# A change to a kernel

A Trainium2 kernel in Tile. Each change is traced through the code before it is run; then its result is given, and at the end why.

## The inputs

The reference program's inputs, by name, type and shape:

~~~text
x: float32 [6250, 256]
src: int32 [100000]
dst: int32 [100000]
edge_weight: float32 [100000]
L0_gnn_W: float32 [256, 256]
L0_gnn_b: float32 [256]
L0_mix_Wq: float32 [256, 256]
L0_mix_Wkv: float32 [512, 256]
L0_mix_Wproj: float32 [256, 256]
L0_mix_bproj: float32 [256]
L0_ffn_router_w: float32 [32, 256]
L0_ffn_router_b: float32 [32]
L0_ffn_W1: float32 [32, 256, 64]
L0_ffn_b1: float32 [32, 64]
L0_ffn_W2: float32 [32, 64, 256]
L0_ffn_b2: float32 [32, 256]
L1_gnn_W: float32 [256, 256]
L1_gnn_a_l: float32 [1, 4, 64]
L1_gnn_a_r: float32 [1, 4, 64]
L1_mix_kln_weight: float32 [8, 1, 32]
L1_mix_kln_bias: float32 [8, 1, 32]
L1_mix_vln_weight: float32 [8, 1, 32]
L1_mix_vln_bias: float32 [8, 1, 32]
L1_ffn_gate_w: float32 [256, 16]
L1_ffn_gate_b: float32 [16]
L1_ffn_w1: float32 [16, 256, 512]
L1_ffn_b1: float32 [16, 512]
L1_ffn_w2: float32 [16, 512, 256]
L1_ffn_b2: float32 [16, 256]
L1_ffn_gamma: float32 [256]
L1_ffn_beta: float32 [256]
~~~

## The kernel

This version passes the check below. Parts that the changes do not touch are left out, as marked.

~~~python
from contextlib import ExitStack
import concourse.bass as bass
import concourse.tile as tile
from concourse import mybir
from concourse.bass import ds
from concourse._compat import with_exitstack
F32 = mybir.dt.float32
I32 = mybir.dt.int32
U32 = mybir.dt.uint32
AF = mybir.ActivationFunctionType
OP = mybir.AluOpType
AX = mybir.AxisListType
PSUM = bass.MemoryType.PSUM
DVE = mybir.EngineType.DVE
PE = mybir.EngineType.PE
SP = mybir.EngineType.SP
P = 128
N = 6250
C = 256
E = 100000
NT = 49
LAST = N - (NT - 1) * P
CH = 7
EC = 782
GS = 256
NG = (E + NT * (GS - 1)) // GS
ES = NG * GS // P
NW = (E + GS - 1) // GS
# ... lines 29 to 34 stand in the diff
    return LAST if t == NT - 1 else P
@with_exitstack
def gps_kernel(ctx, tc, x, src, dst, edge_weight, g0_W, g0_b, m0_WqT, m0_WkvT, m0_WpT, m0_bp,
               f0_rwT, f0_rb, f0_W1, f0_b1, f0_W2, f0_b2, g1_W, g1_al, g1_ar,
               m1_kw, m1_kb, m1_vw, m1_vb, f1_gw, f1_gb, f1_w1, f1_b1, f1_w2, f1_b2,
               f1_gamma, f1_beta, out):
    nc = tc.nc
    cst = ctx.enter_context(tc.tile_pool(name="cst", bufs=1))
    iota = cst.tile([P, P], F32, name="iota")
    nc.gpsimd.iota(iota, pattern=[[1, P]], base=0, channel_multiplier=0,
                   allow_small_or_imprecise_dtypes=True)
    pcol = cst.tile([P, 1], F32, name="pcol")
    nc.gpsimd.iota(pcol, pattern=[[1, 1]], base=0, channel_multiplier=1,
                   allow_small_or_imprecise_dtypes=True)
    ident = cst.tile([P, P], F32, name="ident")
    nc.vector.tensor_scalar(ident, iota, pcol, None, op0=OP.is_equal)
    before = cst.tile([P, P], F32, name="before")
    nc.vector.tensor_scalar(before, iota, pcol, None, op0=OP.is_gt)
    ones = cst.tile([P, P], F32, name="ones")
    nc.vector.memset(ones, 1.0)
    eps = cst.tile([P, 1], F32, name="eps")
    nc.vector.memset(eps, LN_EPS)
    xs = cst.tile([P, NT, C], F32, name="xs")
    nc.vector.memset(xs[:, NT - 1, :], 0.0)
    def load_x():
# ... lines 60 to 62 left out
        nc.sync.dma_start(xs[:LAST, NT - 1, :], x[(NT - 1) * P:N, :])
    zero = cst.tile([P, 4 * C], F32, name="zero")
    nc.vector.memset(zero, 0.0)
    def weight(pool, w, name):
        t = pool.tile([P, w.shape[0] // P, w.shape[1]], F32, name=name)
        nc.sync.dma_start(t, w.rearrange("(c p) o -> p c o", p=P))
        return t
    def row(pool, b, name):
        n = b.shape[-1]
        t = pool.tile([1, n], F32, name=name)
        nc.sync.dma_start(t, bass.AP(tensor=b.tensor, offset=b.offset, ap=[[n, 1], [1, n]]))
        return t
    def spread(pool, b, name):
        t = pool.tile([P, C], F32, name=name)
        nc.sync.dma_start(t, bass.AP(tensor=b.tensor, offset=b.offset, ap=[[0, P], [1, C]]))
        return t
    def layernorm(pool, src_t, out_t, n):
        st = pool.tile([P, CH, 6], F32, name="ln_st")
# ... lines 81 to 83 left out
        for i in range(n):
            nc.vector.bn_stats(st[:, i, :], src_t[:, i, :])
            nc.vector.bn_aggr(mv[:, i, :], st[:, i, :])
        nc.scalar.activation(sd[:, :n], mv[:, :n, 1], AF.Sqrt, bias=eps)
        nc.vector.reciprocal(rs[:, :n], sd[:, :n])
        for i in range(n):
            nc.vector.tensor_scalar(out_t[:, i, :], src_t[:, i, :], mv[:, i, 0:1], rs[:, i:i + 1],
                                    op0=OP.subtract, op1=OP.mult)
    def transposed(pool, pps, t, name):
        p = pps.tile([P, 2, P], F32, name="tr")
        for c in range(2):
            nc.tensor.transpose(p[:, c, :], t[:, c * P:(c + 1) * P], ident)
        s = pool.tile([P, 2, P], F32, name=name)
        nc.scalar.copy(s, p)
        return s
    def affine(p, aT, w, brow):
        for c in range(2):
            nc.tensor.matmul(p, aT[:, c, :], w[:, c, :], start=c == 0, stop=False)
        nc.tensor.matmul(p, ones[0:1, :], brow, start=False, stop=True)
    def slots(pool, tmp, pps, bk, ncol, nb, gs, pad):
        cnt = pool.tile([P, nb], F32, name="s_cnt")
        for b in range(nb):
            eq = tmp.tile([P, ncol], F32, name="s_eq")
            nc.vector.tensor_scalar(eq, bk, float(b), None, op0=OP.is_equal, op1=OP.add,
# ... lines 108 to 110 left out
        nc.tensor.matmul(pp[:, 1, :], ones, cnt, start=True, stop=True)
        gi = pool.tile([P, 2, nb], I32, name="s_gi")
        nc.vector.tensor_scalar(gi[:, 0, :], pp[:, 1, :], float(gs - 1), None, op0=OP.add)
# ... lines 114 to 118 left out
        nc.vector.tensor_tensor_scan(gend, gn, gn, 0.0, op0=OP.add, op1=OP.bypass)
# ... lines 120 to 122 left out
        nc.vector.scalar_tensor_tensor(base[:, :nb], gbeg, float(gs), pp[:, 0, :],
                                       op0=OP.mult, op1=OP.add)
        nc.vector.tensor_scalar(base[:, :nb], base[:, :nb], -1.0, None, op0=OP.add)
        nc.vector.memset(base[:, nb:], float((pad or 0) - 1))
        pos = pool.tile([P, ncol], F32, name="s_pos")
        nc.vector.memset(pos, 0.0)
        for b in range(nb if pad is None else nb + 1):
            eq = tmp.tile([P, ncol], F32, name="s_eq")
            nc.vector.tensor_scalar(eq, bk, float(b), None, op0=OP.is_equal)
            sc = tmp.tile([P, ncol], F32, name="s_sc")
            nc.vector.tensor_tensor_scan(sc, eq, eq, 0.0, op0=OP.add, op1=OP.bypass)
            nc.vector.scalar_tensor_tensor(sc, sc, base[:, b:b + 1], eq, op0=OP.add, op1=OP.mult)
            nc.vector.tensor_add(pos, pos, sc)
        return pos, gbeg, gend
    def owners(pool, gend, nb, ng):
        gi = pool.tile([1, ng], F32, name="o_gi")
        nc.gpsimd.iota(gi, pattern=[[1, ng]], base=0, channel_multiplier=0,
                       allow_small_or_imprecise_dtypes=True)
        own = pool.tile([1, ng], F32, name="o_own")
        nc.vector.memset(own, 0.0)
        for b in range(nb - 1):
            nc.vector.scalar_tensor_tensor(own, gi, gend[0:1, b:b + 1], own,
                                           op0=OP.is_ge, op1=OP.add)
        return own
    def edge_sort(pool, tmp, pps):
# ... lines 148 to 154 left out
        ki = edges(dst, I32, NT * P)
        nc.vector.tensor_scalar(rec[:, :, 1], ki, float(NT * P - 1), None, op0=OP.min)
        hi = tmp.tile([P, EC], I32, name="e_int")
# ... lines 158 to 160 left out
        nc.vector.tensor_copy(rec[:, :, 0], edges(src, I32, 0))
        nc.vector.tensor_copy(rec[:, :, 2], edges(edge_weight, F32, 0.0))
        pos, _, _ = slots(pool, tmp, pps, bk, EC, NT, 1, E)
        tr = pool.tile([P, EC], I32, name="u_row")
        nc.vector.tensor_copy(tr, pos)
        table = tc.dram_tile([P * EC, 3], F32, name="u_table")
        for c in range(EC):
            st = nc.gpsimd.indirect_dma_start(
                out=table, out_offset=bass.IndirectOffsetOnAxis(ap=tr[:, c:c + 1], axis=0),
                in_=rec[:, c, :], in_offset=None)
            tc.declare_no_dep(st.ins, group="u_table", reason="every edge has a row of its own")
            tc.add_to_no_dep_group("u_table", st.ins)
        back = pool.tile([P, EC, 3], F32, name="u_back")
        nc.sync.dma_start(back, table.rearrange("(p c) w -> p c w", c=EC))
        for k, t in enumerate(sw):
            o = tmp.tile([P, EC], I32 if k < 2 else F32, name=f"u_o{k}")
            nc.vector.tensor_copy(o, back[:, :, k])
            nc.sync.dma_start(t.rearrange("(p c) -> p c", c=EC), o)
    def windows(pool, pps, key, shift, low, own, by, words):
        key = key[:NW * GS].rearrange("(w s) -> w s", s=GS)
        nb = NW // P
        rest = NW - nb * P
        kb = pool.tile([P, 3, nb + 1], I32, name="kb")
# ... lines 184 to 186 left out
        for k, (w0, s) in enumerate(((0, 0), (0, GS - 1), (1, 0))):
            n = NW - w0
            with nc.allow_non_contiguous_dma(reason="a word of each window"):
                nc.sync.dma_start(kb[:, k, :nb], key[w0:w0 + nb * P, s:s + 1].rearrange(
                    "(b p) o -> p (b o)", p=P))
                nc.sync.dma_start(kb[:n - nb * P, k, nb:], key[w0 + nb * P:NW, s:s + 1])
        ti = pool.tile([P, 3, nb + 1], I32, name="ti")
        nc.vector.tensor_scalar(ti, kb, shift, None, op0=OP.arith_shift_right)
        tf = pool.tile([P, 3, nb + 1], F32, name="tf")
        nc.vector.tensor_scalar(tf, ti, float(low), None, op0=OP.subtract)
        cd = pool.tile([P, 2, nb + 1], F32, name="cd")
        nc.vector.tensor_sub(cd, tf[:, 1:3, :], tf[:, 0:2, :])
        nc.vector.tensor_scalar(cd[:, 0, :], cd[:, 0, :], 1.0, None, op0=OP.add)
        nc.vector.tensor_scalar(cd[:, 1, :], cd[:, 1, :], -1.0, None, op0=OP.add)
        pw = pps.tile([P, 2, nb + 1], F32, name="pw")
        nc.tensor.matmul(pw[:, 0, :], before, cd[:, 0, :], start=True, stop=True)
        nc.tensor.matmul(pw[:, 1, :], ones, cd[:, 0, :], start=True, stop=True)
        tot = pool.tile([P, 2, nb + 1], F32, name="tot")
        nc.vector.tensor_copy(tot[:, 0, :], pw[:, 1, :])
        nc.vector.tensor_tensor_scan(tot[:, 1, :], tot[:, 0, :], tot[:, 0, :], 0.0,
                                     op0=OP.add, op1=OP.bypass)
# ... lines 208 to 212 left out
        nc.gpsimd.iota(gi, pattern=[[1, GP]], base=0, channel_multiplier=0,
                       allow_small_or_imprecise_dtypes=True)
        gc = pool.tile([P, GP // P], F32, name="gc")
        nc.gpsimd.iota(gc, pattern=[[P, GP // P]], base=0, channel_multiplier=1,
# ... lines 217 to 226 left out
        wb = pps.tile([P, GP // P, 2], F32, name="wb")
        for g in range(GP // P):
            for b in range(nb + 1):
                nc.tensor.matmul(wb[:, g, :], cmp[:, b, g * P:(g + 1) * P], od[:, :, b],
                                 start=b == 0, stop=False)
            nc.tensor.matmul(wb[:, g, :], ones[0:1, :], first, start=False, stop=True)
        wi = pool.tile([P, GP // P], I32, name="wi")
        nc.vector.tensor_scalar(wi, wb[:, :, 0], float(NW - 1), None, op0=OP.min)
        nt = pool.tile([P, GP // P], F32, name="nt")
        nc.vector.tensor_add(nt, wb[:, :, 1], gc)
        nc.vector.tensor_scalar(nt, nt, float(P), None, op0=OP.mult)
# ... lines 238 to 241 left out
        nc.vector.scalar_tensor_tensor(orow, wr, tf[0:1, 0, 0:1], gi[0:1, :], op0=OP.add, op1=OP.add)
        nc.vector.tensor_scalar(orow[:, :NG], orow[:, :NG], float(NT - 1), None, op0=OP.min)
        for t, n in zip(own, by):
            nc.vector.tensor_scalar(t, orow[:, :NG], float(n), None, op0=OP.mult)
        for g in range(GP // P):
            ts = slice(2 * g * P, min(2 * (g + 1) * P, ES))
            n = (ts.stop - ts.start) // 2
            def put(val, out):
                tp = pps.tile([P, 2, P], F32, name="tp", bufs=2)
                for j in range(2):
# ... lines 252 to 264 stand in the diff
        return v
    def expert_slots(name, ne, nk):
        ns = (N * nk + ne * (P - 1)) // P
        xs_d = tc.dram_tile([ns * P, C], F32, name=name + "_xs")
        ys_d = tc.dram_tile([ns * P, C], F32, name=name + "_ys")
        for j in range(0, ns, 4):
            n = min(4, ns - j)
# ... lines 272 to 278 stand in the diff
        val = [pool.tile([P, GS], F32, name=f"val{k}") for k in range(2)]
        nc.vector.tensor_copy(val[0], raw[0])
        nc.vector.tensor_scalar(val[1], raw[1], nt, None, op0=OP.subtract)
# ... lines 282 to 299 stand in the diff
        for t, a, pad in ((si, src, NT * P - 1), (di, dst, 0)):
            nc.vector.memset(t[rows_ // 32 * 32:, :], pad)
            nc.scalar.dma_start(t[:rows_, :], a[0:rows_ * SC].rearrange("(p c) -> p c", c=SC))
            nc.scalar.dma_start(t[rows_:rows_ + 1, :E - rows_ * SC],
                                a[rows_ * SC:E].rearrange("(o c) -> o c", o=1))
        nc.vector.tensor_scalar(si, si, LB, TAG, op0=OP.logical_shift_left, op1=OP.bitwise_or)
        key = tmp.tile([P, SC], F32, name="o_x")
        nc.vector.tensor_tensor(key.bitcast(I32), si, di, op=OP.bitwise_or)
        pint = pool.tile([P, 1], I32, name="o_p")
        nc.vector.tensor_copy(pint, pcol)
        bit = pool.tile([P, 8], I32, name="o_bit")
        for i in range(8):
            nc.vector.tensor_scalar(bit[:, i:i + 1], pint, i, 1, op0=OP.arith_shift_right,
                                    op1=OP.bitwise_and)
        sg = pool.tile([P, 8], F32, name="o_sg")
        nc.vector.tensor_scalar(sg, bit, -2.0, 1.0, op0=OP.mult, op1=OP.add)
# ... lines 316 to 318 left out
        def signed(x, i):
            y = tmp.tile([P, SC], F32, name="o_x")
            nc.vector.tensor_scalar(y, x, ch[:, i:i + 1], None, op0=OP.mult)
# ... lines 322 to 325 left out
        def step(x, h, flip=False, psum=False):
            y = tmp.tile([P, SC], F32, name="o_x")
            (a, b), (c, d) = halves(x, h), halves(y, h)
            if psum:
                e = pool.tile([P, SC // 2], F32, name="o_z").rearrange("p (n h) -> p n h", h=h)
                nc.scalar.copy(e, b)
# ... lines 332 to 339 left out
        def turned(x):
            p = pps.tile([P, SC], F32, name="o_t")
            for b in range(SC // P):
                s = slice(b * P, (b + 1) * P)
                nc.tensor.transpose(p[:, s], x[:, s], ident)
# ... lines 345 to 348 left out
            for j in reversed(range(k)):
                x = step(x, 1 << j)
        for k in range(7):
            x = turned(signed(x, k + 1))
            for j in reversed(range(k + 1)):
                x = step(x, 1 << j, psum=j == k)
            x = turned(x)
            for j in reversed(range(10)):
# ... lines 357 to 364 stand in the diff
    full = (P - 1) * EC
    with tc.tile_pool(name="c0", bufs=1) as cp, tc.tile_pool(name="c0p", bufs=1, space=PSUM) as cps:
        da = cp.tile([P, EC], I32, name="da")
        db = cp.tile([P, EC], I32, name="db")
        nc.vector.memset(da[P - 32:, :], 0)
        nc.vector.memset(db[P - 32:, :], N)
        nc.sync.dma_start(da[:P - 1, :], dst[0:full].rearrange("(p c) -> p c", c=EC))
        nc.sync.dma_start(da[P - 1:P, :E - 1 - full], dst[full:E - 1].rearrange("(o c) -> o c", o=1))
        nc.scalar.dma_start(db[:P - 1, :], dst[1:full + 1].rearrange("(p c) -> p c", c=EC))
        nc.scalar.dma_start(db[P - 1:P, :E - 1 - full], dst[full + 1:E].rearrange("(o c) -> o c", o=1))
        padi = cp.tile([1, 2, P * EC - E], I32, name="padi")
# ... lines 376 to 386 left out
        nc.vector.scalar_tensor_tensor(down, da, 0.0, db, op0=OP.add, op1=OP.is_gt, accum_out=nd)
        np_ = cps.tile([P, 1], F32, name="np")
        nc.tensor.matmul(np_, ones, nd, start=True, stop=True)
        ndi = cst.tile([1, 1], I32, name="ndi")
        nc.vector.tensor_copy(ndi, np_[0:1, :])
# ... lines 392 to 394 left out
    with tc.If(falls[0] > 0):
        with tc.tile_pool(name="u0", bufs=1) as up, tc.tile_pool(name="u0t", bufs=2) as ut, \
                tc.tile_pool(name="u0p", bufs=1, space=PSUM) as ups:
            edge_sort(up, ut, ups)
    with tc.tile_pool(name="l0", bufs=1) as lp:
        lo0 = lp.tile([P, ES], F32, name="lo0")
        wt0 = lp.tile([P, ES], F32, name="wt0")
        idx0 = lp.tile([P, ES], I32, name="idx0")
        agg = lp.tile([P, NT * C], F32, name="agg")
        xnT = lp.tile([P, 2, NT * P], F32, name="xnT")
        wq = weight(lp, m0_WqT, "wq")
        wkv = weight(lp, m0_WkvT, "wkv")
        wp = weight(lp, m0_WpT, "wp")
        bp = row(lp, m0_bp, "bp")
        with tc.tile_pool(name="w0", bufs=1) as wpl, tc.tile_pool(name="x0w", bufs=2) as xw, \
                tc.tile_pool(name="w0p", bufs=1, space=PSUM) as wps, \
                tc.tile_pool(name="x0p", bufs=2, space=PSUM) as xps:
            w0 = weight(wpl, g0_W, "w0")
            b0 = spread(wpl, g0_b, "b0")
            windows(wpl, wps, sw[1], 7, 0, [own0], [C], words0)
            for t0 in range(0, NT, CH):
                xn = agg[:, t0 * C:(t0 + CH) * C].rearrange("p (t c) -> p t c", c=C)
                layernorm(xw, xs[:, t0:t0 + CH, :], xn, CH)
                for i in range(CH):
                    t = t0 + i
                    r = rows(t)
                    p = xps.tile([P, 2, P], F32, name="tr")
                    for c in range(2):
                        nc.tensor.transpose(p[:, c, :], xn[:, i, c * P:(c + 1) * P], ident)
                    xT = xnT[:, :, t * P:(t + 1) * P]
                    nc.scalar.copy(xT, p)
# ... lines 426 to 429 left out
                    nc.scalar.copy(y, pr)
                    nc.sync.dma_start(xw_d[t * P:t * P + r, :], y[:r, :])
                nc.vector.tensor_copy(xn, b0[:, None, :].to_broadcast([P, CH, C]))
        with tc.tile_pool(name="g0w", bufs=4) as gw, \
                tc.tile_pool(name="g0p", bufs=2, space=PSUM) as gps:
            def linear_attention():
                with tc.tile_pool(name="m0", bufs=1) as mp, tc.tile_pool(name="m0w", bufs=2) as mw:
# ... lines 437 to 441 left out
                    def elu1(o, p, shape):
                        lo = mw.tile(shape, F32, name="elu_lo")
                        nc.vector.tensor_scalar(lo, p, 0.0, None, op0=OP.min)
                        ex = mw.tile(shape, F32, name="elu_ex")
                        nc.scalar.activation(ex, lo, AF.Exp)
                        nc.vector.scalar_tensor_tensor(o, p, 0.0, ex, op0=OP.max, op1=OP.add)
                    with tc.tile_pool(name="m0p", bufs=2, space=PSUM) as pps, \
                            tc.tile_pool(name="m0c", bufs=1, space=PSUM) as pcs:
                        cps = [pcs.tile([P, P + 1], F32, name=f"ctx{i}") for i in range(2)]
                        for t in range(NT):
# ... lines 452 to 456 left out
                            k = mw.tile([P, C], F32, name="k")
                            elu1(k, kv[:, :C], [P, C])
                            v1 = v1s[t % 3]
                            nc.scalar.copy(v1[:, :, :P], kv[:, C:].rearrange("p (h d) -> p h d", h=2))
# ... lines 461 to 469 left out
                    with tc.tile_pool(name="m0q", bufs=1, space=PSUM) as pps:
# ... lines 471 to 496 left out
            for g in range(NG):
                if g % 8 == 0:
                    off = group_values(own0, g, DVE, (NT - 1) * C)
                ps = gps.tile([P, C], F32, name="ps")
                for j in range(2):
# ... lines 502 to 504 left out
                    S = gw.tile([P, P], F32, name="S")
                    nc.vector.tensor_scalar(S, iota, lo0[:, t:t + 1], wt0[:, t:t + 1],
                                            op0=OP.is_equal, op1=OP.mult)
                    nc.tensor.matmul(ps, S, xg, start=j == 0, stop=j == 1)
                a = agg[:, ds(off[g % 8], C)]
                nc.vector.tensor_tensor(a, a, ps, op=OP.add)
# ... lines 511 to 516 left out
        for t0 in range(0, NT, CH):
            a = agg[:, t0 * C:(t0 + CH) * C]
            x_ = xs[:, t0:t0 + CH, :].rearrange("p t c -> p (t c)")
            nc.vector.scalar_tensor_tensor(x_, a, 0.0, x_, op0=OP.max, op1=OP.add)
    def experts(name, ne, nk, hid, w1_d, b1_d, w2_d, b2_d, rw_d, rb_d, ns, xs_d, ys_d, finish, beside=None):
        nc_f = (hid + P - 1) // P
        hp_ = min(hid, P)
        with tc.tile_pool(name=name, bufs=1) as fp, tc.tile_pool(name=name + "w", bufs=2) as fw:
            rw = weight(fp, rw_d, "rw")
# ... lines 526 to 533 left out
            top = fp.tile([P, NT, 8], F32, name="top")
            nc.vector.memset(top[:, NT - 1, :], 0.0)
            with tc.tile_pool(name=name + "p", bufs=2, space=PSUM) as pps:
                for t0 in range(0, NT, CH):
                    layernorm(fw, xs[:, t0:t0 + CH, :], xn[:, t0:t0 + CH, :], CH)
                    for t in range(t0, t0 + CH):
                        r = rows(t)
                        xT = transposed(fw, pps, xn[:, t, :], "xT")
                        lp = pps.tile([P, ne], F32, name="lp")
                        affine(lp, xT, rw, rb)
                        lg = fw.tile([P, ne], F32, name="lg")
                        nc.scalar.copy(lg, lp)
                        nc.vector.max(top[:r, t, :], lg[:r, :])
                        ti = fw.tile([P, 8], U32, name="ti")
                        nc.vector.max_index(ti[:r, :], top[:r, t, :], lg[:r, :])
                        nc.vector.tensor_copy(key[:r, :, t], ti[:r, :nk])
                pos, gbeg, gend = slots(fp, fw, pps, key.rearrange("p k t -> p (k t)"), nk * NT,
                                        ne, P, None)
                pi = fp.tile([P, nk * NT], I32, name="pi")
                nc.vector.tensor_copy(pi, pos)
                own = owners(fp, gend, ne, ns)
                owni = fp.tile([1, ns], I32, name="owni")
                nc.vector.tensor_copy(owni, own)
                ge = fp.tile([P, 2], F32, name="ge")
                for k, gg in enumerate((gbeg, gend)):
                    p1 = pps.tile([P, 1], F32, name="lp")
                    nc.tensor.matmul(p1[:ne], gg[0:1, :], ones[0:1, 0:1], start=True, stop=True)
                    nc.vector.tensor_copy(ge[:ne, k:k + 1], p1[:ne])
                ti_ = fp.tile([ne, ns], F32, name="tidx")
                nc.gpsimd.iota(ti_, pattern=[[1, ns]], base=0, channel_multiplier=0,
# ... lines 564 to 567 left out
                nc.vector.scalar_tensor_tensor(hot, ti_, ge[:ne, 0:1], late,
                                               op0=OP.is_ge, op1=OP.subtract)
            for k in range(nk):
                for t in range(NT):
                    r = rows(t)
                    st = nc.gpsimd.indirect_dma_start(
                        out=xs_d, in_=xn[:r, t, :], in_offset=None,
                        out_offset=bass.IndirectOffsetOnAxis(
                            ap=pi[:r, k * NT + t:k * NT + t + 1], axis=0))
                    tc.declare_no_dep(st.ins, group=name, reason="every token has rows of its own")
                    tc.add_to_no_dep_group(name, st.ins)
            if beside:
                beside()
            with tc.tile_pool(name=name + "q", bufs=2, space=PSUM) as pps, \
                    tc.tile_pool(name=name + "v", bufs=3) as fv:
                for i in range(ns):
                    if i % 8 == 0:
                        ex = group_values(owni, i, SP, ne - 1)
                    e = ex[i % 8]
                    w1 = fv.tile([P, 2, hid], F32, name="w1")
                    nc.sync.dma_start(w1, w1_d[ds(e, 1), :, :].rearrange("o (c p) f -> p (o c) f", p=P))
                    w2 = fv.tile([hp_, nc_f, C], F32, name="w2")
                    nc.sync.dma_start(w2, w2_d[ds(e, 1), :, :].rearrange("o (c p) f -> p (o c) f", p=hp_))
# ... lines 591 to 594 left out
                    hot_b = hot[:, i:i + 1].to_broadcast([ne, P])
                    for f in range(nc_f):
                        fs = slice(f * P, f * P + hp_)
                        for c in range(2):
                            nc.tensor.matmul(hpz[:, f, :], w1[:, c, fs], xT[:, c, :],
# ... lines 600 to 608 left out
                    nc.scalar.activation(y, yp, AF.Relu if nk == 1 else AF.Copy)
                    nc.scalar.dma_start(ys_d[i * P:(i + 1) * P, :], y)
            finish(fp, fw, xn, top, pi, ys_d)
    def finish0(fp, fw, xn, top, pi, ys_d):
        for t in range(NT):
            yg = fw.tile([P, C], F32, name="yg", bufs=4)
            gather(yg, ys_d, pi[:, t:t + 1])
            nc.vector.tensor_add(xs[:, t, :], xs[:, t, :], yg)
    def order1():
        with tc.tile_pool(name="e1", bufs=1) as ep, tc.tile_pool(name="e1t", bufs=3) as et, \
                tc.tile_pool(name="e1p", bufs=1, space=PSUM) as eps_:
# ... lines 620 to 630 stand in the diff
            w1 = weight(mp, g1_W, "g1w")
            al = spread(mp, g1_al, "al")
            ar = spread(mp, g1_ar, "ar")
            kw, kb, vw, vb = (spread(mp, a, n) for a, n in
                              ((m1_kw, "kw"), (m1_kb, "kb"), (m1_vw, "vw"), (m1_vb, "vb")))
            xn = mp.tile([P, NT, C], F32, name="xn")
            kvp = [pcs.tile([P, P], F32, name=f"kv{i}") for i in range(2)]
            kv_sb = mp.tile([P, 2, P], F32, name="kv_sb")
            nc.vector.memset(kv_sb, 0.0)
            for t0 in range(0, NT, CH):
                layernorm(mw, xs[:, t0:t0 + CH, :], xn[:, t0:t0 + CH, :], CH)
                xc = xn[:, t0:t0 + CH, :]
                for t in range(t0, t0 + CH):
                    r = rows(t)
                    xT = transposed(mw, pps, xn[:, t, :], "xT")
# ... lines 646 to 660 stand in the diff
                nc.vector.tensor_scalar(mean, mean, 1.0 / 32, None, op0=OP.mult)
                cen = mp.tile([P, CH * 8, 32], F32, name="cen")
                nc.vector.tensor_tensor(cen, x4, mean[:, :, None].to_broadcast([P, CH * 8, 32]),
                                        op=OP.subtract)
                sq = mp.tile([P, CH * 8, 32], F32, name="sq")
                nc.scalar.activation(sq, cen, AF.Square)
                sd = mw.tile([P, CH * 8], F32, name="sd")
                nc.vector.tensor_reduce(sd, sq, AX.X, OP.add)
                nc.scalar.activation(sd, sd, AF.Sqrt, scale=1.0 / 31)
                nc.vector.tensor_scalar(sd, sd, LN_EPS, None, op0=OP.add)
                nc.vector.reciprocal(sd, sd)
                nc.vector.tensor_tensor(cen, cen, sd[:, :, None].to_broadcast([P, CH * 8, 32]),
                                        op=OP.mult)
# ... lines 674 to 676 left out
                for o, w, b in ((kk, kw, kb), (vv, vw, vb)):
                    nc.vector.tensor_tensor(o, nrm, w[:, None, :].to_broadcast([P, CH, C]), op=OP.mult)
                    nc.vector.tensor_tensor(o, o, b[:, None, :].to_broadcast([P, CH, C]), op=OP.add)
                for i in range(CH):
                    r = rows(t0 + i)
                    for hh in range(2):
                        s = slice(hh * P, (hh + 1) * P)
                        nc.tensor.matmul(kvp[hh], kk[:r, i, s], vv[:r, i, s],
                                         start=t0 + i == 0, stop=t0 + i == NT - 1)
            for hh in range(2):
                for j in range(4):
                    b = slice(32 * j, 32 * j + 32)
                    nc.vector.tensor_scalar(kv_sb[b, hh, b], kvp[hh][b, b], 1.0 / N, None, op0=OP.mult)
            for t in range(NT):
                xT = transposed(mw, pps, xn[:, t, :], "xT")
                op = pps.tile([P, 2, P], F32, name="hp")
                for hh in range(2):
                    nc.tensor.matmul(op[:, hh, :], xT[:, hh, :], kv_sb[:, hh, :], start=True, stop=True)
# ... lines 695 to 790 stand in the diff
            nc.vector.reciprocal(den, den)
            for t in range(NT):
                av = accv[:, t, :C].rearrange("p (k d) -> p k d", k=4)
                nc.vector.tensor_tensor(av, av, den[:, t, :, None].to_broadcast([P, 4, 64]), op=OP.mult)
                nc.vector.tensor_add(xs[:, t, :], xs[:, t, :], accv[:, t, :C])
    def finish1(fp, fw, xn, top, pi, ys_d):
        gam = spread(fp, f1_gamma, "gam")
        bet = spread(fp, f1_beta, "bet")
        wt = fp.tile([P, 2, NT], F32, name="wt")
        df = fp.tile([P, NT], F32, name="df")
        nc.vector.tensor_sub(df, top[:, :, 1], top[:, :, 0])
        nc.scalar.activation(df, df, AF.Exp)
        nc.vector.tensor_scalar(wt[:, 0, :], df, 1.0, None, op0=OP.add)
        nc.vector.reciprocal(wt[:, 0, :], wt[:, 0, :])
        nc.vector.tensor_mul(wt[:, 1, :], df, wt[:, 0, :])
        for t0 in range(0, NT, CH):
            for t in range(t0, t0 + CH):
                for k in range(2):
                    yg = fw.tile([P, C], F32, name="yg", bufs=6)
                    gather(yg, ys_d, pi[:, k * NT + t:k * NT + t + 1])
                    nc.vector.scalar_tensor_tensor(xn[:, t, :], yg, wt[:, k, t:t + 1], xn[:, t, :],
                                                   op0=OP.mult, op1=OP.add)
            xc = xn[:, t0:t0 + CH, :]
            yn = fw.tile([P, CH, C], F32, name="yn")
            layernorm(fw, xc, yn, CH)
            nc.vector.tensor_tensor(yn, yn, gam[:, None, :].to_broadcast([P, CH, C]), op=OP.mult)
            nc.vector.tensor_tensor(yn, yn, bet[:, None, :].to_broadcast([P, CH, C]), op=OP.add)
            nc.vector.tensor_tensor(yn, yn, xs[:, t0:t0 + CH, :], op=OP.add)
            for t in range(t0, t0 + CH):
                r = rows(t)
                nc.sync.dma_start(out[t * P:t * P + r, :], yn[:r, t - t0, :])
# ... lines 822 to 833 left out
def _program(inputs):
# ... lines 835 to 838 left out
    for name in _INS:
# ... lines 840 to 846 left out
        args.append(nc.dram_tensor(f"in_{name}", a.shape, mybir.dt.from_np(a.dtype),
                                   kind="ExternalInput").ap())
    args.append(nc.dram_tensor("out_0", (N, C), F32, kind="ExternalOutput").ap())
# ... lines 850 to 857 left out
~~~

## The check

Each version is built for the chip and then run in the instruction-level simulator with its race detector on. The run must end, and the outputs must be finite and agree with the reference within bounds. A version can fail by a data race, a semaphore race, a deadlock, NaN or inf, wrong values, a read of memory that it has not written, or a refusal by the build. The simulator fills memory that was never written with NaN and refuses most reads of bytes that still belong to an earlier tile. Tile gives a tile its slot at its first write; tiles of one tag take their slots in the order in which the code first writes them, while other ready work may be reordered; a deadlock over slots is found when the kernel is built.

## Change 1, to the kernel above

~~~diff
--- before.py
+++ after.py
@@ -29,6 +29,8 @@
 GP = 512
 SC = 1024
 LB = 13
+GT = 32
+LOW = -1.0e38
 TAG = 1 << 30
 LN_EPS = 1e-5
 def rows(t):
@@ -252,13 +254,13 @@
                     nc.tensor.transpose(tp[:, j, :], val[:, j * P:(j + 1) * P], ident)
                 nc.scalar.copy(out[:, ts].rearrange("p (g j) -> p g j", j=2),
                                tp[:, :, :n].rearrange("p j g -> p g j"))
-            words(pool, wi[:, g:g + 1], nt[:, g:g + 1], put)
+            words(pool, wi[:, g:g + 1], nt[:, g:g + 1], put, g, n)
     def gather(o, tab, idx):
         nc.gpsimd.indirect_dma_start(
             out=o, out_offset=None, in_=tab,
             in_offset=bass.IndirectOffsetOnAxis(ap=idx, axis=0))
-    def group_values(t, g, engine, top):
-        n = min(8, t.shape[1] - g)
+    def group_values(t, g, engine, top, n=8):
+        n = min(n, t.shape[1] - g)
         _, v = nc.values_load_multi_w_load_instructions(
             t[0:1, g:g + n], engines=[engine], min_val=0, max_val=top,
             skip_runtime_bounds_check_because="a count of comparisons, scaled")
@@ -272,7 +274,7 @@
             nc.sync.dma_start(xs_d[j * P:(j + n) * P, :].rearrange("(p t) c -> p (t c)", p=P),
                               zero[:, :n * C])
         return ns, xs_d, ys_d
-    def words0(pool, wi, nt, put):
+    def words0(pool, wi, nt, put, g, n):
         raw = [pool.tile([P, GS], F32 if k == 2 else I32, name=f"raw{k}", bufs=2) for k in range(3)]
         for r, t in zip(raw, sw):
             gather(r, t.rearrange("(w s) -> w s", s=GS), wi)
@@ -282,18 +284,36 @@
         put(val[0], idx0)
         put(val[1], lo0)
         put(raw[2], wt0)
-    def words1(pool, wi, nt, put):
-        raw = pool.tile([P, GS], I32, name="raw", bufs=2)
-        gather(raw, srt1[:NW * GS].rearrange("(w s) -> w s", s=GS), wi)
+    def words1(pool, wi, nt, put, g, n):
+        view = srt1[:NW * GS].rearrange("(w s) -> w s", s=GS)
+        raw = pool.tile([P, GS + 1], I32, name="raw", bufs=2)
+        gather(raw[:, 1:], view, wi)
+        wb = pool.tile([P, 1], I32, name="wb", bufs=2)
+        nc.vector.tensor_scalar(wb, wi, -1.0, 0.0, op0=OP.add, op1=OP.max)
+        prev = pool.tile([P, GS], I32, name="prev", bufs=2)
+        gather(prev, view, wb)
+        nc.vector.tensor_copy(raw[:, 0:1], prev[:, GS - 1:])
         it = pool.tile([P, GS], I32, name="it", bufs=2)
-        nc.vector.tensor_scalar(it, raw, (1 << LB) - 1, None, op0=OP.bitwise_and)
-        is_ = pool.tile([P, GS], I32, name="is", bufs=2)
+        nc.vector.tensor_scalar(it, raw[:, 1:], (1 << LB) - 1, None, op0=OP.bitwise_and)
+        is_ = pool.tile([P, GS + 1], I32, name="is", bufs=2)
         nc.vector.tensor_scalar(is_, raw, LB, None, op0=OP.arith_shift_right)
         val = [pool.tile([P, GS], F32, name=f"val{k}") for k in range(2)]
         nc.vector.tensor_copy(val[0], it)
-        nc.vector.tensor_scalar(val[1], is_, nt, float(TAG >> LB), op0=OP.subtract, op1=OP.subtract)
+        nc.vector.tensor_scalar(val[1], is_[:, 1:], nt, float(TAG >> LB), op0=OP.subtract,
+                                op1=OP.subtract)
         put(val[0], idx1)
         put(val[1], lo1)
+        pen = pool.tile([P, GS], F32, name="pen", bufs=2)
+        nc.vector.tensor_tensor(pen, is_[:, 1:], is_[:, :GS], op=OP.is_equal)
+        nc.vector.tensor_scalar(pen, pen, 1.0, -LOW, op0=OP.subtract, op1=OP.mult)
+        sp = pool.tile([P, 2, 2], F32, name="sp", bufs=2)
+        nc.vector.tensor_copy(sp[:, 0, :], pen[:, ::P])
+        nc.vector.tensor_reduce(sp[:, 1, :], pen.rearrange("p (j s) -> p j s", j=2)[:, :, 1:],
+                                AX.X, OP.min)
+        g0 = g * P
+        nc.sync.dma_start(pen_d[g0 * GS:(g0 + n) * GS].rearrange("(g s) -> g s", s=GS), pen[:n, :])
+        for k, d in enumerate((q_d, sp_d)):
+            nc.sync.dma_start(d[2 * g0:2 * (g0 + n)].rearrange("(g j) -> g j", j=2), sp[:n, k, :])
     def edge_order(pool, tmp, pps, out):
         si, di = (tmp.tile([P, SC], F32, name="o_x").bitcast(I32) for _ in range(2))
         rows_ = E // SC
@@ -357,8 +377,11 @@
                 x = step(x, 1 << j, psum=j == 9)
         nc.sync.dma_start(out.rearrange("(p c) -> p c", c=SC), x.bitcast(I32))
     own0 = cst.tile([1, NG], I32, name="own0")
-    own1 = [cst.tile([1, NG], I32, name=f"own1_{i}") for i in range(3)]
+    own1 = [cst.tile([1, NG], I32, name=f"own1_{i}") for i in range(2)]
     srt1 = tc.dram_tile([P * SC], I32, name="srt1")
+    pen_d = tc.dram_tile([(ES + 1) * P], F32, name="pen_d")
+    q_d = tc.dram_tile([ES + 1], F32, name="q_d")
+    sp_d = tc.dram_tile([ES], F32, name="sp_d")
     xw_d = tc.dram_tile([N, C], F32, name="xw_d")
     sw = [tc.dram_tile([P * EC], dt, name=n) for n, dt in
           (("s_src", I32), ("s_dst", I32), ("s_wgt", F32))]
@@ -620,11 +643,19 @@
             edge_order(ep, et, eps_, srt1)
     experts("f0", 32, 1, 64, f0_W1, f0_b1, f0_W2, f0_b2, f0_rwT, f0_rb,
             *slots_f0, finish0, order1)
-    h_d = tc.dram_tile([N, C], F32, name="h_d")
-    hr_d = tc.dram_tile([N, 4], F32, name="hr_d")
+    CR = C + 4
+    h_d = tc.dram_tile([N, CR], F32, name="h_d")
     with tc.tile_pool(name="g1", bufs=1) as gp, ExitStack() as ctx_edge:
-        hlm = gp.tile([P, NT, 8], F32, name="hlm")
-        hr = gp.tile([P, NT, 4], F32, name="hr")
+        hl = gp.tile([P, NT, 4], F32, name="hl")
+        lo1 = gp.tile([P, ES], F32, name="lo1")
+        idx1 = gp.tile([P, ES], I32, name="idx1")
+        with tc.tile_pool(name="w1", bufs=1) as wpl, \
+                tc.tile_pool(name="w1p", bufs=1, space=PSUM) as wps:
+            windows(wpl, wps, srt1, LB + 7, TAG >> (LB + 7), own1, [4, CR], words1)
+            last = wpl.tile([1, P], F32, name="last")
+            nc.vector.memset(last, LOW)
+            nc.sync.dma_start(pen_d[ES * P:].rearrange("(o s) -> o s", o=1), last)
+            nc.sync.dma_start(q_d[ES:].rearrange("(o s) -> o s", o=1), last[:, 0:1])
         with tc.tile_pool(name="m1", bufs=1) as mp, tc.tile_pool(name="m1w", bufs=2) as mw, \
                 tc.tile_pool(name="m1p", bufs=2, space=PSUM) as pps, \
                 tc.tile_pool(name="m1c", bufs=1, space=PSUM) as pcs:
@@ -646,15 +677,15 @@
                     hp = pps.tile([P, C], F32, name="hp")
                     for c in range(2):
                         nc.tensor.matmul(hp, xT[:, c, :], w1[:, c, :], start=c == 0, stop=c == 1)
-                    h = mw.tile([P, C], F32, name="h")
+                    hh_ = mw.tile([P, CR], F32, name="h")
+                    h = hh_[:, :C]
                     nc.vector.tensor_scalar(h, hp, 0.0, None, op0=OP.min)
                     nc.vector.scalar_tensor_tensor(h, hp, 0.0, h, op0=OP.max, op1=OP.add)
-                    nc.sync.dma_start(h_d[t * P:t * P + r, :], h[:r, :])
-                    for a, o in ((al, hlm[:, t, 0:4]), (ar, hr[:, t, :])):
+                    for a, o in ((al, hl[:, t, :]), (ar, hh_[:, C:])):
                         pr = mw.tile([P, 4, 64], F32, name="pr")
                         nc.vector.tensor_mul(pr.rearrange("p k d -> p (k d)"), h, a)
                         nc.vector.tensor_reduce(o, pr, AX.X, OP.add)
-                    nc.sync.dma_start(hr_d[t * P:t * P + r, :], hr[:r, t, :])
+                    nc.sync.dma_start(h_d[t * P:t * P + r, :], hh_[:r, :])
                 x4 = xc.rearrange("p t (h d) -> p (t h) d", d=32)
                 mean = mw.tile([P, CH * 8], F32, name="mean")
                 nc.vector.tensor_reduce(mean, x4, AX.X, OP.add)
@@ -695,96 +726,150 @@
                 nc.vector.tensor_add(xn[:, t, :], xn[:, t, :], op.rearrange("p a b -> p (a b)"))
                 nc.vector.tensor_add(xs[:, t, :], xs[:, t, :], xn[:, t, :])
         gp2 = ctx_edge.enter_context(tc.tile_pool(name="g1e", bufs=1))
-        gmin = gp.tile([P, 1], F32, name="gmin")
-        lo1 = gp2.tile([P, ES], F32, name="lo1")
-        idx1 = gp2.tile([P, ES], I32, name="idx1")
-        with tc.tile_pool(name="w1", bufs=1) as wpl, tc.tile_pool(name="w1p", bufs=1, space=PSUM) as wps:
-            windows(wpl, wps, srt1, LB + 7, TAG >> (LB + 7), own1, [4, 8, C + 4], words1)
-        hre = gp2.tile([P, ES, 4], F32, name="hre")
-        mx = gp2.tile([P, NT * 4], F32, name="mx")
-        nc.vector.memset(mx, 0.0)
-        with tc.tile_pool(name="g1a", bufs=3) as gw, \
-                tc.tile_pool(name="g1ap", bufs=2, space=PSUM) as pps:
-            lm = gw.tile([P, 1], F32, name="lm")
-            nc.vector.tensor_reduce(lm, hr.rearrange("p t k -> p (t k)"), AX.X, OP.min)
-            lp = pps.tile([P, P], F32, name="lp")
-            nc.tensor.transpose(lp[0:1, :], lm, ident)
-            l1 = gw.tile([1, 1], F32, name="l1")
-            nc.vector.tensor_reduce(l1, lp[0:1, :], AX.X, OP.min)
-            lp = pps.tile([P, P], F32, name="lp")
-            nc.tensor.matmul(lp[:, 0:1], ones[0:1, :], l1, start=True, stop=True)
-            nc.vector.tensor_copy(gmin, lp[:, 0:1])
-            for g in range(NG):
-                if g % 8 == 0:
-                    off = group_values(own1[0], g, DVE, (NT - 1) * 4)
-                pm = pps.tile([P, 2, 4, P], F32, name="pm")
-                for j in range(2):
-                    t = 2 * g + j
-                    gather(hre[:, t, :], hr_d, idx1[:, t:t + 1])
-                    S = gw.tile([P, P], F32, name="S", bufs=4)
-                    nc.vector.tensor_scalar(S, iota, lo1[:, t:t + 1], None, op0=OP.is_equal)
-                    hs = gw.tile([P, 4], F32, name="hs", bufs=4)
-                    nc.vector.tensor_scalar(hs, hre[:, t, :], gmin, None, op0=OP.subtract)
-                    D = gw.tile([P, 4, P], F32, name="D", bufs=4)
-                    for k in range(4):
-                        nc.scalar.activation(D[:, k, :], ident, AF.Copy, scale=hs[:, k:k + 1])
-                    nc.tensor.matmul(pm[:, j].rearrange("p k e -> p (k e)"), S,
-                                     D.rearrange("p k e -> p (k e)"), start=True, stop=True)
-                mt = gw.tile([P, 4], F32, name="mt")
-                nc.vector.tensor_reduce(mt, pm.rearrange("p j k e -> p k j e"), AX.XY, OP.max)
-                a = mx[:, ds(off[g % 8], 4)]
-                nc.vector.tensor_tensor(a, a, mt, op=OP.max)
-            z = gw.tile([P, NT, 4], F32, name="z")
-            nc.vector.scalar_tensor_tensor(z, mx.rearrange("p (t k) -> p t k", k=4), gmin,
-                                           hlm[:, :, 0:4], op0=OP.add, op1=OP.add)
-            nc.vector.scalar_tensor_tensor(hlm[:, :, 4:8], z, 0.2, z, op0=OP.mult, op1=OP.max)
-        acc = gp2.tile([P, NT * (C + 4)], F32, name="acc")
+        acc = gp2.tile([P, NT * CR], F32, name="acc")
         nc.vector.memset(acc, 0.0)
-        hlmf = hlm.rearrange("p t k -> p (t k)")
+        hlf = hl.rearrange("p t k -> p (t k)")
         with tc.tile_pool(name="g1b", bufs=2) as gw, \
                 tc.tile_pool(name="g1bp", bufs=2, space=PSUM) as pps:
-            for g0 in range(0, NG, 4):
-                ng = min(4, NG - g0)
-                if g0 % 8 == 0:
-                    off = group_values(own1[2], g0, DVE, (NT - 1) * (C + 4))
-                    ofe = group_values(own1[1], g0, PE, (NT - 1) * 8)
-                nt = 2 * ng
+            def onehot(t0, m):
                 S = gw.tile([P, 8, P], F32, name="S")
-                ST = gw.tile([P, 8, P], F32, name="ST")
-                hg = gw.tile([P, 8, C], F32, name="hg")
-                hs = gw.tile([P, 8, C + 4], F32, name="hs")
-                pe = pps.tile([P, 8, 8], F32, name="pe")
-                for i in range(nt):
-                    t = 2 * g0 + i
-                    gather(hg[:, i, :], h_d, idx1[:, t:t + 1])
-                    nc.vector.tensor_scalar(S[:, i, :], iota, lo1[:, t:t + 1], None, op0=OP.is_equal)
-                for i0 in range(0, nt, 4):
-                    n = min(4, nt - i0)
-                    sp = pps.tile([P, 4, P], F32, name="sp")
-                    for i in range(n):
-                        nc.tensor.transpose(sp[:, i, :], S[:, i0 + i, :], ident)
-                    nc.scalar.copy(ST[:, i0:i0 + n, :], sp[:, :n, :])
-                for i in range(nt):
-                    nc.tensor.matmul(pe[:, i, :], ST[:, i, :],
-                                     hlmf[:, ds(ofe[(g0 + i // 2) % 8], 8)], start=True, stop=True)
-                z = gw.tile([P, 8, 4], F32, name="z")
-                nc.vector.tensor_add(z[:, :nt], hre[:, 2 * g0:2 * g0 + nt, :], pe[:, :nt, 0:4])
-                nc.vector.scalar_tensor_tensor(z[:, :nt], z[:, :nt], 0.2, z[:, :nt],
+                nc.vector.tensor_tensor(
+                    S[:, :m, :], iota[:, None, :].to_broadcast([P, m, P]),
+                    lo1[:, t0:t0 + m, None].to_broadcast([P, m, P]), op=OP.is_equal)
+                return S
+            def fetch(t0, n):
+                hg = []
+                for u in range(0, n, 8):
+                    h8 = gw.tile([P, 8, CR], F32, name="hg", bufs=8)
+                    for i in range(min(8, n - u)):
+                        t = t0 + u + i
+                        gather(h8[:, i, :], h_d, idx1[:, t:t + 1])
+                    hg.append(h8)
+                pe = pps.tile([P, GT, 4], F32, name="pe")
+                for u in range(0, n, 8):
+                    m = min(8, n - u)
+                    ofe = group_values(own1[0], (t0 + u) // 2, PE, (NT - 1) * 4, m // 2)
+                    S = onehot(t0 + u, m)
+                    ST = gw.tile([P, 8, P], F32, name="ST", bufs=1)
+                    for i0 in range(0, m, 4):
+                        w = min(4, m - i0)
+                        sp = pps.tile([P, 4, P], F32, name="sp", bufs=1)
+                        for i in range(w):
+                            nc.tensor.transpose(sp[:, i, :], S[:, i0 + i, :], ident)
+                        nc.scalar.copy(ST[:, i0:i0 + w, :], sp[:, :w, :])
+                    for i in range(m):
+                        nc.tensor.matmul(pe[:, u + i, :], ST[:, i, :], hlf[:, ds(ofe[i // 2], 4)],
+                                         start=True, stop=True)
+                np_ = n * 4
+                pen = gw.tile([P, P + 1], F32, name="pen")
+                nc.sync.dma_start(pen[:np_, :], bass.AP(
+                    tensor=pen_d.tensor, offset=pen_d.offset + t0 * P,
+                    ap=[[P, n], [0, 4], [1, P + 1]]))
+                qs = gw.tile([1, 2, GT + 1], F32, name="qs")
+                nc.sync.dma_start(qs[:, 0, :n + 1], q_d[t0:t0 + n + 1].rearrange("(o t) -> o t", o=1))
+                nc.sync.dma_start(qs[:, 1, :n], sp_d[t0:t0 + n].rearrange("(o t) -> o t", o=1))
+                return hg, pe, pen, qs
+            def weigh(t0, n, hg, pe, pen, qs, before_):
+                np_ = n * 4
+                z = gw.tile([P, GT, 4], F32, name="z")
+                for u in range(0, n, 8):
+                    m = min(8, n - u)
+                    nc.vector.tensor_tensor(z[:, u:u + m, :], hg[u // 8][:, :m, C:],
+                                            pe[:, u:u + m, :], op=OP.add)
+                nc.vector.scalar_tensor_tensor(z[:, :n], z[:, :n], 0.2, z[:, :n],
                                                op0=OP.mult, op1=OP.max)
-                nc.vector.tensor_sub(z[:, :nt], z[:, :nt], pe[:, :nt, 4:8])
-                nc.scalar.activation(hs[:, :nt, C:], z[:, :nt], AF.Exp)
-                for i in range(nt):
+                zT = pps.tile([P, P], F32, name="zT", bufs=1)
+                nc.tensor.transpose(zT[:np_, :], z.rearrange("p t k -> p (t k)")[:, :np_], ident)
+                def scans(ini):
+                    f = gw.tile([P, P], F32, name="fw")
+                    nc.vector.tensor_tensor_scan(f[:np_], pen[:np_, :P], zT[:np_], ini[0],
+                                                 op0=OP.add, op1=OP.max)
+                    r = gw.tile([P, P], F32, name="rv")
+                    nc.vector.tensor_tensor_scan(r[:np_, ::-1], pen[:np_, :0:-1], zT[:np_, ::-1],
+                                                 ini[1], op0=OP.add, op1=OP.max)
+                    return f, r
+                f, r = scans((LOW, LOW))
+                rw = pps.tile([P, 2, P], F32, name="rw", bufs=1)
+                nc.tensor.transpose(rw[0:1, 0, :np_], f[:np_, P - 1:P], ident[:np_, :np_])
+                nc.tensor.transpose(rw[0:1, 1, :np_], r[:np_, 0:1], ident[:np_, :np_])
+                st = gw.tile([1, 2, GT], F32, name="st")
+                nc.vector.tensor_add(st[:, 0, :n], qs[:, 0, :n], qs[:, 1, :n])
+                nc.vector.tensor_add(st[:, 1, :n], qs[:, 0, 1:n + 1], qs[:, 1, :n])
+                xr = gw.tile([1, GT + 1, 4], F32, name="xr")
+                yr = gw.tile([1, GT + 1, 4], F32, name="yr")
+                if before_ is None:
+                    nc.vector.memset(xr[:, 0, :], LOW)
+                else:
+                    nc.vector.tensor_copy(xr[:, 0, :], before_)
+                nc.vector.memset(yr[:, n, :], LOW)
+                ab = rw[0:1, :, :].rearrange("p a (t k) -> p a t k", k=4)
+                for k in range(4):
+                    nc.vector.tensor_tensor_scan(xr[:, 1:n + 1, k], st[:, 0, :n], ab[:, 0, :n, k],
+                                                 xr[:, 0, k:k + 1], op0=OP.add, op1=OP.max)
+                    nc.vector.tensor_tensor_scan(yr[:, :n, k][:, ::-1], st[:, 1, :n][:, ::-1],
+                                                 ab[:, 1, :n, k][:, ::-1], LOW,
+                                                 op0=OP.add, op1=OP.max)
+                cl = pps.tile([P, 8], F32, name="cl", bufs=1)
+                nc.tensor.transpose(cl[:np_, 0:1], xr[:, :n, :].rearrange("p t k -> p (t k)"),
+                                    ident[0:1, 0:1])
+                nc.tensor.transpose(cl[:np_, 1:2], yr[:, 1:n + 1, :].rearrange("p t k -> p (t k)"),
+                                    ident[0:1, 0:1])
+                ini = gw.tile([P, 2], F32, name="ini")
+                nc.vector.tensor_copy(ini[:np_], cl[:np_, 0:2])
+                f, r = scans((ini[:np_, 0:1], ini[:np_, 1:2]))
+                nc.vector.tensor_tensor(f[:np_], f[:np_], r[:np_], op=OP.max)
+                mT = pps.tile([P, P], F32, name="zT", bufs=1)
+                nc.tensor.transpose(mT[:, :np_], f[:np_, :], ident[:np_, :np_])
+                nc.vector.tensor_tensor(z[:, :n], z[:, :n],
+                                        mT[:, :np_].rearrange("p (t k) -> p t k", k=4),
+                                        op=OP.subtract)
+                for u in range(0, n, 8):
+                    m = min(8, n - u)
+                    nc.scalar.activation(hg[u // 8][:, :m, C:], z[:, u:u + m, :], AF.Exp)
+                if before_ is not None:
+                    sc = gw.tile([1, 3, 4], F32, name="sc")
+                    nc.vector.tensor_tensor(sc[:, 0, :], xr[:, 0, :], yr[:, 0, :], op=OP.max)
+                    nc.vector.tensor_tensor(sc[:, 0, :], xr[:, 0, :], sc[:, 0, :], op=OP.subtract)
+                    nc.vector.tensor_scalar(sc[:, 1, 0:1], qs[:, 0, 0:1], 0.0, None, op0=OP.is_equal)
+                    nc.scalar.activation(sc[:, 2, :], sc[:, 0, :], AF.Exp, scale=sc[:, 1, 0:1])
+                    nc.vector.tensor_scalar(sc[:, 2, :], sc[:, 2, :], 1.0, None, op0=OP.subtract)
+                    oh = gw.tile([1, P], F32, name="oh")
+                    nc.vector.tensor_scalar(oh, iota[0:1, :], lo1[0:1, t0:t0 + 1], None,
+                                            op0=OP.is_equal)
+                    nc.tensor.matmul(cl[:, 4:8], oh, sc[:, 2, :], start=True, stop=True)
+                    fc = gw.tile([P, 4], F32, name="fc")
+                    nc.vector.tensor_scalar(fc, cl[:, 4:8], 1.0, None, op0=OP.add)
+                    off = group_values(own1[1], t0 // 2, DVE, (NT - 1) * CR, 1)
+                    a = acc[:, ds(off[0], CR)]
                     nc.vector.tensor_tensor(
-                        hs[:, i, :C].rearrange("p (k d) -> p k d", k=4),
-                        hg[:, i, :].rearrange("p (k d) -> p k d", k=4),
-                        hs[:, i, C:, None].to_broadcast([P, 4, 64]), op=OP.mult)
-                for g in range(ng):
-                    ps = pps.tile([P, C + 4], F32, name="ps")
-                    for j in range(2):
-                        nc.tensor.matmul(ps, S[:, 2 * g + j, :], hs[:, 2 * g + j, :],
-                                         start=j == 0, stop=j == 1)
-                    a = acc[:, ds(off[(g0 + g) % 8], C + 4)]
-                    nc.vector.tensor_tensor(a, a, ps, op=OP.add)
+                        a[:, :C].rearrange("p (k d) -> p k d", k=4),
+                        a[:, :C].rearrange("p (k d) -> p k d", k=4),
+                        fc[:, :, None].to_broadcast([P, 4, 64]), op=OP.mult)
+                    nc.vector.tensor_tensor(a[:, C:], a[:, C:], fc, op=OP.mult)
+                return xr[:, n, :]
+            def gain(t0, n, hg):
+                for u in range(0, n, 8):
+                    m = min(8, n - u)
+                    h8 = hg[u // 8]
+                    off = group_values(own1[1], (t0 + u) // 2, DVE, (NT - 1) * CR, m // 2)
+                    S = onehot(t0 + u, m)
+                    v = h8[:, :m, :C].rearrange("p i (k d) -> p i k d", k=4)
+                    nc.vector.tensor_tensor(v, v, h8[:, :m, C:, None].to_broadcast([P, m, 4, 64]),
+                                            op=OP.mult)
+                    for g in range(m // 2):
+                        ps = pps.tile([P, CR], F32, name="ps")
+                        for j in range(2):
+                            nc.tensor.matmul(ps, S[:, 2 * g + j, :], h8[:, 2 * g + j, :],
+                                             start=j == 0, stop=j == 1)
+                        a = acc[:, ds(off[g], CR)]
+                        nc.vector.tensor_tensor(a, a, ps, op=OP.add)
+            chunks = [(t, min(GT, ES - t)) for t in range(0, ES, GT)]
+            held, most = fetch(*chunks[0]), None
+            for i, (t0, n) in enumerate(chunks):
+                ahead = fetch(*chunks[i + 1]) if i + 1 < len(chunks) else None
+                most = weigh(t0, n, *held, most)
+                gain(t0, n, held[0])
+                held = ahead
             accv = acc.rearrange("p (t c) -> p t c", c=C + 4)
             den = gw.tile([P, NT, 4], F32, name="den")
             nc.vector.tensor_scalar(den, accv[:, :, C:], 1e-16, None, op0=OP.add)
~~~

### Trace

1. The hunks in order.
- Constants: `GT = 32`, `LOW = -1.0e38`.
- `windows` passes `g, n` to `words`; `group_values` gains a count.
- `words1`: `raw` and `is_` widen to GS+1; new tiles `wb`, `prev`, `pen`, `sp`; stores to `pen_d`, `q_d`, `sp_d`.
- `own1` has two tiles; three new DRAM tiles.
- `h_d` becomes [N, 260]; `windows` for layer 1 moves ahead of `m1`; the tails of `pen_d` and `q_d` are written from `last`.
- `hh_` holds h and the four `ar` scores.
- The edge phase becomes `fetch`, `weigh`, `gain`: PSUM tags `pe`, `sp`, `zT`, `rw`, `cl`, `ps`; SBUF tags `hg` (bufs 8), `S`, `ST`, `pen`, `qs`, `xr`.

2. Sizes. NG = (100000 + 49·255)//256 = 439 and ES = 878. GP//P = 4; `n` is 128, 128, 128, then (878−768)/2 = 55, which sums to 439. Chunks: 27 of 32 tiles, then t0 = 864 with n = 14, np_ = 56. In that chunk m = 8, then 6, so `m // 2` = 4, 3, and group (872//2)+3 = 439 ends exactly at NG.

3. DRAM coverage. `pen_d` is written over [0, 439·256) = [0, 878·128), and `last` fills row 878. `q_d` and `sp_d` get 878 words, `q_d[878]` comes from `last`. The last read is `q_d[864:879]`. The last `pen` byte read is word (864+13)·128+128 = 878·128, inside (ES+1)·P. Every word read is written. The stores `sp[:n, k, :]` have a contiguous last dim of 2.

4. `words1`. `wb = max(wi−1, 0)` stays in range. `is_` is about 2^17 + src, exact in fp32. `pen = (eq − 1)·1e38` is 0 or −1e38. `st` adds two such terms, −2e38. Can the scan `st + state` overflow? With state LOW the sum is −3e38, above −3.4e38, and `max` with the finite `ab` follows. In `scans`, `pen + ini` is at least −2e38. No inf arises.

5. PSUM in `g1bp`: `pe` 512 B × 2, `sp` 2 KiB × 1, `zT` 1, `rw` 1, `cl` 1, `ps` 1040 B × 2: 8 banks. `m1p`, `m1c` and `w1p` are closed by then, so 8 of 8 fit. Each VectorE instruction has at most one PSUM tensor input: `pe`, `zT`, `ab`, `mT`, `cl` or `ps`. The matmuls into `pe[:, u + i, :]` and `cl[:, 4:8]` each set `start=True`. The Trainium skill, PSUM — Partial Sum Buffer, states that this clears bits and leaves data, so the neighbouring columns survive. `ps` is the only accumulating group and owns its bank.

6. SBUF. In `m1`, `gp` now holds `lo1` and `idx1` (7024 B) and `hl` (784 B) and loses `hlm` and `hr` (2352 B): growth of about 5.4 KiB. Lines 674 to 676 define `kk`, `vv`, `nrm` and are left out, so that total cannot be formed. Edge phase: `xs` 50176, `acc` 50960, `hg` 8 × 8320 = 66560, `S` 8192, `ST` 4096, `gp` 7808, `own0` and `own1` 5268, `zero` 4096, four 512 B constants 2048, small `gw` tags about 8500. That is about 207,700 B against about 208 KiB, roughly 5.2 KiB spare on the printed tiles.

7. Slots. Order: fetch0, fetch1, weigh0, gain0, fetch2, weigh1. `hg`: two chunks hold 4 + 4 = 8 slots; fetch2 takes those of chunk 0 after gain0, which needs nothing from fetch2. `pe`, `pen`, `qs`: two live, the third waits on weigh0. `S`: each tile is released by its own transposes or matmuls; gain0's S follows fetch1's in code order, and fetch2's follow gain0's. fetch2's second S waits for `ST`, whose readers wait for a `pe` slot freed early in weigh0. `zT` (bufs 1): `mT` waits for the second `scans`, its own producer. `fw`, `rv`: first pair and second pair use two slots. `xr`: chunk i is released by the copy into chunk i+1's tile, two slots. No cycle appears.

8. The `pen` load. The destination is `pen[:np_, :]`, 128 × 129; the source `[[P, n], [0, 4], [1, P + 1]]` gives 32·4·129 elements, in (t k) order, matching the rows of `zT`. The Trainium skill, DMA: Bandwidth & Descriptors, allows a source to repeat. The dims differ between the two sides; whether the builder splits the partition dim to match is not settled by any printed line.

9. Reads of written bytes in the last chunk. `z[:, :14]` is written and `[:, :56]` of its flat view is read. `f[:56]`, `rw[0:1, :, :56]`, `xr[:, :15]`, `yr[:, :15]`, `cl[:56, 0:2]` are all written before use. `h8[:, :6]` is gathered in all 260 columns. `idx1` is the low 13 bits of the key, dst < N or pad 0, all rows of `h_d` that `hh_[:r, :]` wrote.

10. Scan arithmetic within a window. Forward: `max(pen[i] + state, z[i])` resets where the src changes. Reverse: `pen[:np_, :0:-1]` is columns 128..1, paired with elements 127..0, so element i uses the link to i+1. `st[0] = q[t] + sp[t]` passes a carry only through a tile that is one run; `ini[0]` then meets `pen[0] = q[t]`. The reverse carry `yr[t+1]` meets `pen[128] = q[t+1]`. These agree.

11. Repeated windows. A window that spans two node tiles appears in groups g and g+1 with the same `wi`. Does the chain follow the right edges? At the start of copy g+1, `pen[0]` compares with the last edge of window w−1, yet the carry comes from the end of copy g, the last edge of w. At the end of copy g, element 255 links to `pen[0]` of g+1, which says nothing of it. Edges foreign to the group have a zero one-hot row, so `pe` is 0 and z is lrelu(hr), finite. A run A closing window w and continuing into w+1 is owned by copy g+1; its forward and reverse links to the following group use `prev` of w+1, which is correct. A run B opening window w is owned by copy g, whose `pen[0]` links to the last copy of w−1, correct. In copy g, the tail belongs to the next tile and is masked by S; in copy g+1 the head is masked likewise. The false links therefore touch masked edges only. Their Exp stays at most 1, since the subtracted max includes their own z.

12. Chunk boundary. Earlier edges of the running node used max `xr[0]`; later ones use max(`xr[0]`, `yr[0]`). `fc` rescales the row by exp of the difference when `q == 0`, else the scale is 0 and the factor 1. If t0 opens a repeated copy, `lo1[0, t0]` is negative, `oh` is zero and `fc` is 1. If t0 opens a first copy, the previous group owns the run as its tail, so `xr[0]` is its true max. For window 0, `prev` is its own last edge, and `xr[0]` is LOW. Padding groups past the last real one clamp `wi` and `orow`; `nt` is unclamped, so their rows are masked; lines 208 to 241 are partly left out. The rescale, then the adds of gain, touch `acc` through register offsets on VectorE, with the dependencies tracked on the tile.

13. Weighing. No printed line shows an unwritten read, a slot cycle, an overflow or wrong arithmetic. What remains open is a refusal: SBUF with about 5 KiB spare, reversed scans, the broadcast DMA. The riskiest new access is the `pen` read one word past the last tile, closed by `nc.sync.dma_start(pen_d[ES * P:]..., last)`. The version should pass.

Verdict before the run: it passes the check (chance of passing: 62 in 100).

### Result

The version passed the check. It also gave the right result on a Trainium2 chip.

## Why change 1 passed

A near version produced NaN or inf:

~~~text
NonfiniteError: st_20864 has 2 nonfinite elements, 6.25%
~~~

From that version to this one:

~~~diff
--- before.py
+++ after.py
@@ -31,5 +31,5 @@
 LB = 13
 GT = 32
-LOW = -3.0e38
+LOW = -1.0e38
 TAG = 1 << 30
 LN_EPS = 1e-5
~~~

The riskiest place is the carry chain in `weigh`, where penalties are summed in fp32. `words1` makes `pen` by `nc.vector.tensor_scalar(pen, pen, 1.0, -LOW, op0=OP.subtract, op1=OP.mult)`, so each entry is 0 or LOW. `q_d` and `sp_d` come from `pen`, and the tail of `q_d` from `last`, set to LOW. `nc.vector.tensor_add(st[:, 0, :n], qs[:, 0, :n], qs[:, 1, :n])` and its twin add two such terms, and the scans add `st` to a state that can start at LOW. The deciding rule comes from the code and fp32 arithmetic: twice LOW, the value these adds can store in `st`, must stay above about −3.4e38, and three times LOW must too if the sum inside the scans is to stay finite. With `LOW = -1.0e38` the sums are −2e38 and −3e38, both finite.

The near version differs only in `LOW = -3.0e38`. A tile with a break at its start and another inside gives −6e38, which is −inf. The message names `st_20864`, the tile these two adds write, with 2 nonfinite elements, 6.25%: 2 of 32, one row of `GT` entries. It does not say which row. No chip result is given for the near version; each scan takes `max` with a finite term, so the −inf would likely have been discarded there.

The trace in hindsight. The forecast was right. Step 4 decided it: `st` at −2e38, the scan at −3e38. Step 2's "group (872//2)+3 = 439 ends exactly at NG" has the right value, 436 + 3, so it stands. Step 6's large terms recount to 199,204, but its 8,500 for the small `gw` tags leaves out `den` (2 × 784 B). With `den` they come to about 10,000, so the spare is about 3.7 KiB, not the 5.2 KiB of step 6 or the 5 KiB of step 13. The growth of `gp` is 5.3 KiB, not 5.4. The result settles SBUF space in `m1` and the edge phase, the broadcast `pen` load of step 8 and the reversed scans. Step 6 (`kk`, `vv`, `nrm`) and step 12 (padding groups) rested on left-out lines. Step 13 named the `pen` tail read as riskiest; the near version points at the `st` sum.

To carry over. Where a large finite constant stands in for −inf as a penalty, count the most such terms any add or scan sums, including a seed, and check the total against the fp32 limit of about 3.4e38.
